# A change to a kernel

A Trainium2 kernel in raw Bass. Each change is traced through the code before it is run; then its result is given, and at the end why.

## The inputs

From the reference program:

~~~python
kernel_name = 'mk_seq_preln_d1_jaxref_r8_cdaf72'
_drawn_inputs = setup_inputs
def setup_inputs(seed: int=0):
    np.random.seed(seed)
    _w = jnp.asarray
    def _L0_attn_setup():
        import jax, jax.numpy as jnp
        import numpy as np
        E = 128
        H = 16
        HD = E // H
        MAX_REL = 20
        key = jax.random.key(seed)
        ks = jax.random.split(key, 12)
        B, S = (4, 128)
        def lin_w(k):
            return jax.random.normal(k, (E, E), dtype=jnp.float32) * (1.0 / np.sqrt(E))
        return {'hidden_states': jax.random.normal(ks[0], (B, S, E), dtype=jnp.float32), 'Wq': lin_w(ks[1]), 'bq': jnp.zeros((E,), jnp.float32), 'Wk': lin_w(ks[2]), 'bk': jnp.zeros((E,), jnp.float32), 'Wv': lin_w(ks[3]), 'bv': jnp.zeros((E,), jnp.float32), 'Wo': lin_w(ks[4]), 'bo': jnp.zeros((E,), jnp.float32), 'rel_k': jax.random.uniform(ks[5], (2 * MAX_REL + 1, HD), jnp.float32, -0.24, 0.24), 'rel_v': jax.random.uniform(ks[6], (2 * MAX_REL + 1, HD), jnp.float32, -0.24, 0.24)}
    _L0_attn_in = _L0_attn_setup()
    def _L0_ffn_setup():
        import jax, jax.numpy as jnp
        import numpy as np
        DIM = 128
        HIDDEN = 384
        SCALE = 1.0 / 127.0
        def _dequant(w_int, dtype):
            return w_int.astype(dtype) * jnp.asarray(SCALE, dtype)
        key = jax.random.key(seed)
        k_x, k_g, k_u, k_d = jax.random.split(key, 4)
        x = jax.random.normal(k_x, (4, 256, DIM), dtype=jnp.float32)
        w_gate = jax.random.randint(k_g, (HIDDEN, DIM), -127, 128, dtype=jnp.int32)
        w_up = jax.random.randint(k_u, (HIDDEN, DIM), -127, 128, dtype=jnp.int32)
        w_down = jax.random.randint(k_d, (DIM, HIDDEN), -127, 128, dtype=jnp.int32)
        return {'x': x, 'w_gate': w_gate, 'w_up': w_up, 'w_down': w_down}
    _L0_ffn_in = _L0_ffn_setup()
    _d = {'L0_attn_hidden_states': _L0_attn_in['hidden_states'], 'L0_attn_Wq': _L0_attn_in['Wq'], 'L0_attn_bq': _L0_attn_in['bq'], 'L0_attn_Wk': _L0_attn_in['Wk'], 'L0_attn_bk': _L0_attn_in['bk'], 'L0_attn_Wv': _L0_attn_in['Wv'], 'L0_attn_bv': _L0_attn_in['bv'], 'L0_attn_Wo': _L0_attn_in['Wo'], 'L0_attn_bo': _L0_attn_in['bo'], 'L0_attn_rel_k': _L0_attn_in['rel_k'], 'L0_attn_rel_v': _L0_attn_in['rel_v'], 'L0_ffn_w_gate': _L0_ffn_in['w_gate'], 'L0_ffn_w_up': _L0_ffn_in['w_up'], 'L0_ffn_w_down': _L0_ffn_in['w_down']}
    _x0 = _d['L0_attn_hidden_states']
    _d['L0_attn_hidden_states'] = jax.random.normal(jax.random.fold_in(jax.random.key(seed), 1), (16, 512, 128), dtype=_x0.dtype)
    del _x0
    return _d
def setup_inputs(seed=0):
    import zlib
    import numpy as np
    out = dict(_drawn_inputs(seed))
    spreads = {'L0_attn_bq': (0.0, 0.53),
     'L0_attn_bk': (0.0, 0.8),
     'L0_attn_bv': (0.0, 0.1),
     'L0_attn_bo': (0.0, 0.1)}
    factors = {'L0_attn_rel_k': 2.784}
    for name, (base, spread) in spreads.items():
        noise = np.random.default_rng([zlib.crc32(name.encode()), seed]).standard_normal(out[name].shape)
        drawn = base * np.exp(spread * noise) if base else spread * noise
        out[name] = jnp.asarray(drawn.astype(out[name].dtype))
    for name, factor in factors.items():
        out[name] = (out[name] * factor).astype(out[name].dtype)
    return out
~~~

## The kernel

This version passes the check below. Parts that the changes do not touch are left out, as marked.

~~~python
from contextlib import ExitStack
import numpy as np
import concourse.bass as bass
from concourse import mybir
F32 = mybir.dt.float32
BF16 = mybir.dt.bfloat16
I32 = mybir.dt.int32
ALU = mybir.AluOpType
ACT = mybir.ActivationFunctionType
AX_X, AX_XY = mybir.AxisListType.X, mybir.AxisListType.XY
ONES_BF16 = float(np.array([0x3F803F80], np.uint32).view(np.float32)[0])
P = 128
B, S, E = 16, 512, 128
H, HD = 16, 8
REL = 20
NREL = 2 * REL + 1
T = S // P
U = B * T
F = 384
FC = F // P
EPS = 1e-5
SLOTS = 6
K_SLOT = {0: (0, 3, 5), 1: (1, 4), 2: (2,)}
# ... lines 24 to 39 stand in the diff
NQ4 = 4
ZLO_0 = P + REL - QB
ZLO_W = ZLO_0 + P
ZHI_0 = -QB
ZHI_W = ZHI_0 + REL + P
EXT_0 = 176
EXT = 2 * EXT_0 + 1
VW = 2 * T * H * V16
VGW = VW + 4 * T * H
def bc(ap, axis, n):
    ap = ap.unsqueeze(axis)
    shape = list(ap.shape)
    shape[axis] = n
    return ap.to_broadcast(shape)
class At:
    def __init__(self, it, c, per, total):
        self.it, self.c, self.per, self.total = it, c, per, total
        self.fixed = isinstance(it, int)
    def plus(self, n):
        return At(self.it, self.c + n, self.per, self.total)
    def count(self, each=1, extra=0):
        return self.it * (self.per * each) + (self.c * each + extra)
    def even(self, n):
        return self.it * (self.per // (2 * n)) + self.c // (2 * n)
    def exists(self):
        return not self.fixed or 0 <= self.it * self.per + self.c < self.total
    def since(self, n):
        return not self.fixed or self.it * self.per + self.c >= n
# ... lines 68 to 75 left out
class Memory:
    def __init__(self, nc, ctx):
        self.nc, self.ctx = nc, ctx
    def sb(self, name, shape, dt=F32):
        return self.ctx.enter_context(self.nc.sbuf_tensor(name, shape, dt))
    def ps(self, name, shape, dt=F32):
        return self.ctx.enter_context(self.nc.psum_tensor(name, shape, dt))
    def sem(self, name):
        return self.ctx.enter_context(self.nc.semaphore(name))
def setup_constants(nc, m, k, d):
    s_ld, s_id, s_z, s_vg, s_v = (m.sem("su_" + n) for n in ("loaded", "pool", "zero", "values", "vector"))
    ones = m.sb("su_ones", [P, P])
# ... lines 88 to 98 left out
    def toeplitz_k(dst, width, origin):
        for j in range(QB):
            src = bass.AP(d["rkx"].tensor, EXT_0 - origin - j, [[0, SLOTS], [EXT, HD], [1, width]])
            loads.append((dst[QROW * j:QROW * j + OPR, :], src))
    def toeplitz_v(dst, nq, first):
        src = bass.AP(d["rvx"].tensor, (EXT_0 + first) * HD, [[HD, P], [1, nq * HD]])
# ... lines 105 to 119 left out
    with nc.Block() as block:
        @block.sync
        def _(sp):
            sp.wait_ge(s_z, 1)
            for dst, src in loads:
                sp.dma_start(dst, src).then_inc(s_ld, 16)
        @block.gpsimd
        def _(pool):
            n = 0
            def link(ins):
                nonlocal n
                n += 1
                ins.then_inc(s_id, 1)
                pool.wait_ge(s_id, n)
# ... lines 134 to 137 left out
            for b in range(WR):
                w = k["wmask"][b * WB * HD:(b + 1) * WB * HD, :]
                link(nc.gpsimd.affine_select(out=w, in_=ones[b * WB * HD:(b + 1) * WB * HD, 0:WB], compare_op=ALU.is_ge, fill=0.0,
                                             base=-HD * (WB - 1), pattern=[[HD, WB]], channel_multiplier=1))
                link(nc.gpsimd.affine_select(out=w, in_=w, compare_op=ALU.is_ge, fill=0.0,
# ... lines 143 to 157 stand in the diff
        @block.vector
        def _(dve):
            n = 0
            def link(ins):
                nonlocal n
                n += 1
                ins.then_inc(s_v, 1)
                dve.wait_ge(s_v, n)
# ... lines 166 to 173 stand in the diff
            link(nc.vector.tensor_scalar(z[:, ZLO_W:], z[:, ZLO_W:], rkj[:, 1:2], None, ALU.subtract))
            for part in range(PARTS):
                link(nc.vector.tensor_copy(zp[:, :], z[:, :]))
# ... lines 177 to 188 left out
                link(nc.vector.tensor_tensor(k["bv2"][:, side, :].rearrange("p (h d) -> p h d", d=HD),
                                             bvb[:, :].rearrange("p (h d) -> p h d", d=HD),
                                             bc(rvb[:, side, :], 1, H), ALU.add))
# ... lines 192 to 209 left out
        ins = nc.vector.bn_stats(tmp["st"][:, t, :], x[:, t, :])
# ... lines 211 to 213 left out
        ins = nc.vector.bn_aggr(tmp["mv"][:, t, :], tmp["st"][:, t, :])
    ins.then_inc(s_var, 1)
def inverse_deviation(nc, pool, k, tmp, at, s_var, s_eps, s_rstd):
    pool.wait_ge(s_var, at.count(1, 1))
    nc.gpsimd.tensor_tensor(tmp["std"][:, :], tmp["mv"][:, :, 1], k["eps"][:, 0:1].to_broadcast([P, T]), ALU.add).then_inc(s_eps, 1)
    pool.wait_ge(s_eps, at.count(1, 1))
    nc.gpsimd.tensor_tensor(tmp["rstd"][:, :], tmp["std"][:, :], k["root"][:, 0:1].to_broadcast([P, T]), ALU.pow).then_inc(s_rstd, 1)
def layernorm_rows(nc, x, xn, tmp):
    for t in range(T):
        ins = nc.vector.tensor_scalar(xn[:, t, :], x[:, t, :], tmp["mv"][:, t, 0:1], tmp["rstd"][:, t:t + 1],
                                      ALU.subtract, ALU.mult)
    return ins
# ... lines 226 to 237 stand in the diff
    xnT = m.sb("a_xnT", [P, S])
    QF = [m.sb(f"a_qf{p}", [P, S]) for p in range(2)]
    PB = [m.sb(f"a_parts{p}", [P, 2, PARTS, S], BF16) for p in range(2)]
    VT = k["vg"]
    VR = [m.sb(f"a_vr{p}", [P, S]) for p in range(2)]
# ... lines 243 to 249 left out
    PR = [m.ps(f"a_pr{p}", [P, 2, S]) for p in range(2)]
# ... lines 251 to 256 left out
    def at0(c):
        return At(0, c, 2, B)
    with nc.Block() as block:
        @block.sync
        def _(sp):
            def load_x(at):
                sp.dma_start(X[at.c % 2][:, :, :],
                             d["x"][bass.ds(at.count(), 1)].rearrange("o (t p) e -> p (o t) e", p=P)).then_inc(x_in[at.c % 2], 16)
            load_x(at0(0))
            load_x(at0(1))
            def step(at):
# ... lines 268 to 274 left out
                v, guard = (d[n][bass.ds(at.count(), 1)].rearrange("o p t -> p (o t)") for n in ("v", "guard"))
# ... lines 276 to 353 left out
        def _(act):
            def rows(at):
# ... lines 356 to 359 left out
            def part(at, n, part, bank):
# ... lines 361 to 403 left out
        def _(dve):
            def linker(at, done):
                def link(ins):
                    nonlocal done
                    done += 1
                    ins.then_inc(s["dv"], 1)
                    dve.wait_ge(s["dv"], at.count(NLINK, done))
# ... lines 411 to 413 left out
                def link(ins):
                    ins.then_inc(s["stats"], 1)
                    dve.wait_ge(s["stats"], at.count(1, 1))
# ... lines 417 to 426 left out
            def step(at):
# ... lines 428 to 435 left out
                nc.vector.tensor_tensor(dr[:, :], pd[:, :], db[:, 0, :], ALU.subtract).then_inc(s["dsplit"], 1)
# ... lines 437 to 451 left out
            run(dve, step, 2, B)
def stage_attend(nc, m, k, d):
# ... lines 454 to 483 stand in the diff
        return abs(t - i) <= 1
    def blocks(t, i, g):
# ... lines 486 to 497 stand in the diff
            def load_v(at):
                p = (at.c // T) % 2
                batch = bass.ds(at.it * 2 + at.c // T, 1)
                sp.dma_start(VR[p][:, :], d["v"][batch].rearrange("o p c -> (o p) c")).then_inc(v_in[p], 16)
                sp.dma_start(VG[p][:, VW:], d["guard"][batch].rearrange("o p c -> (o p) c")).then_inc(v_in[p], 16)
            def guard_rows(at):
                sp.wait_ge(s["mt_copied"], at.count(1, 1))
# ... lines 505 to 512 stand in the diff
            guard_rows(at0(0))
            def unit(at):
# ... lines 515 to 521 stand in the diff
                    sp.dma_start(d["xo"][bass.ds(at.count(1, -2), 1)].rearrange("o p c -> (o p) c"), XN[at.c % 2][:, :])\
                        .then_inc(xo_out[at.c % 2], 16)
                if at.plus(1).exists():
                    guard_rows(at.plus(1))
# ... lines 526 to 528 left out
                sp.dma_start(d["xo"][u], XN[u % 2][:, :]).then_inc(xo_out[u % 2], 16)
            for p in range(2):
# ... lines 531 to 598 stand in the diff
                v = VG[p][:, 0:VW].rearrange("p (s t h c) -> p s t h c", s=2, t=T, h=H)
                if t == 0 and at.since(1):
# ... lines 601 to 634 stand in the diff
                pe.wait_ge(s["mp_ready"], at.count(1, 1))
                nc.tensor.transpose(MIB, NP[:, :, :].rearrange("p c h -> p (c h)"), idb[:, :]).then_inc(s["mt_ready"], 1)
            def output_transposes(at):
                pe.wait_ge(s["xt_ready"], at.count(1, 1))
                for g in range(NQ4):
                    ins = nc.tensor.transpose(MI[:, g * P:(g + 1) * P], XT[:, g * P:(g + 1) * P], k["ident"][:, :])
# ... lines 641 to 658 stand in the diff
                        if c == 1:
# ... lines 660 to 695 stand in the diff
        def _(act):
            def exponentials(at, c):
# ... lines 698 to 714 stand in the diff
                    act.wait_ge(s["m_out"], at.count(16))
                nc.scalar.copy(MT[:, :], MI[0:6 * H, 0:P // 2].bitcast(BF16)).then_inc(s["mt_copied"], 1)
            def output_copy(at):
                act.wait_ge(s["pv_ready"], at.count(1, 1))
                if at.since(1):
                    act.wait_ge(s["xtt_ready"], at.count(1))
                nc.scalar.copy(XT[:, :], PV[:, :]).then_inc(s["xt_ready"], 1)
            guard_copy(at0(0))
# ... lines 723 to 731 stand in the diff
        @block.vector
# ... lines 733 to 766 stand in the diff
                dve.wait_ge(s["xtt_ready"], at.count(1, 1))
                v = MI[:, :].rearrange("p (n c) -> p n c", c=32)
                nc.vector.reciprocal(RD[:, :], v[:, :, HD]).then_inc(s["rd"], 1)
                dve.wait_ge(s["rd"], at.count(1, 1))
                if at.since(2):
                    dve.wait_ge(xo_out[at.c % 2], at.even(1) * 16)
# ... lines 773 to 798 stand in the diff
    XNT = [m.sb(f"c_xnT{p}", [P, S]) for p in range(2)]
    xn, fin, aT = m.sb("c_xn", [P, T, E]), m.sb("c_fin", [P, T, E]), m.sb("c_aT", [P, S])
    sg, hh = m.sb("c_sg", [P, FC, S]), m.sb("c_hh", [P, FC, S])
    tmp = {"st": m.sb("c_st", [P, T, 6]), "mv": m.sb("c_mv", [P, T, 2]), "std": m.sb("c_std", [P, T]),
           "rstd": m.sb("c_rstd", [P, T]), "gap": m.sb("c_gap", [P, 1])}
    pA, pT, py, po = (m.ps(f"c_p{n}", [P, S]) for n in ("a", "t", "y", "o"))
# ... lines 805 to 809 left out
    def at0(c):
        return At(0, c, 2, B)
    with nc.Block() as block:
        @block.sync
        def _(sp):
            def load(at):
                p = at.c % 2
                sp.dma_start(XA[p][:, :, :], d["xo"][bass.ds(at.count(T), T)].rearrange("t p e -> p t e")).then_inc(x_in[p], 16)
                sp.dma_start(X[p][:, :, :], d["x"][bass.ds(at.count(), 1)].rearrange("o (t p) e -> p (o t) e", p=P)).then_inc(x_in[p], 16)
            load(at0(0))
            load(at0(1))
            def step(at):
# ... lines 822 to 825 left out
                sp.dma_start(d["out"][bass.ds(at.count(), 1)].rearrange("o (t p) e -> p (o t) e", p=P), fin[:, :, :]).then_inc(s["out"], 16)
# ... lines 827 to 829 left out
        def _(pool):
            def biased(at):
                x = X[at.c % 2]
                pool.wait_ge(x_in[at.c % 2], at.even(1) * 32 + 32)
                nc.gpsimd.tensor_tensor(x[:, :, :], x[:, :, :], bc(k["bo"][:, :], 1, T), ALU.add).then_inc(s["xb"], 1)
# ... lines 835 to 928 left out
        def _(dve):
# ... lines 930 to 937 left out
                def link(ins):
                    ins.then_inc(s["dv"], 1)
                    dve.wait_ge(s["dv"], at.count(1, 1))
# ... lines 941 to 946 left out
            def hidden(at, c):
# ... lines 948 to 951 left out
                nc.vector.tensor_tensor(hh[:, c, :], sg[:, c, :], PU[(at.c * FC + c) % 2][:, :], ALU.mult).then_inc(s["hid"], 1)
            residual(at0(0))
            normalise(at0(0))
            def step(at):
# ... lines 956 to 966 left out
                nc.vector.tensor_tensor(fin[:, :, :], po[:, :].rearrange("p (t e) -> p t e", t=T), X1[at.c % 2][:, :, :],
                                        ALU.add).then_inc(s["fin"], 1)
            run(dve, step, 2, B)
def program(nc, d):
# ... lines 971 to 974 left out
    with ExitStack() as keep:
        m = Memory(nc, keep)
        k = {"ident": m.sb("ident", [P, P]), "wmask": m.sb("wmask", [P, WB]),
             "red": m.sb("red", [P, WR, V16]), "z": m.sb("z", [P, ZLO_W + ZHI_W], BF16),
             "tvd": m.sb("tvd", [P, P * HD]), "tvm": m.sb("tvm", [P, CW * HD]), "tvp": m.sb("tvp", [P, CW * HD]),
             "wq": m.sb("wq", [P, P]), "wk": m.sb("wk", [P, P]), "wv": m.sb("wv", [P, P]), "wo": m.sb("wo", [P, P]),
             "bq": m.sb("bq", [P, 1]), "bk0": m.sb("bk0", [P, 1]), "relend": m.sb("relend", [P, H]),
             "bv2": m.sb("bv2", [P, 2, P]), "bo": m.sb("bo", [P, P]), "relbd": m.sb("relbd", [P, 2, H * REL], BF16),
             "wg": m.sb("wg", [P, F]), "wu": m.sb("wu", [P, F]), "wd": m.sb("wd", [P, FC, P]),
# ... lines 984 to 991 stand in the diff
            with ExitStack() as ctx:
                stage(nc, Memory(nc, ctx), k, d)
def kernel(**inputs):
# ... lines 995 to 1001 left out
    arrays = {
# ... lines 1003 to 1007 left out
        "rkj": np.tile(rel_k[[0, NREL - 1]].T, (SLOTS, 1)),
# ... lines 1009 to 1019 left out
~~~

## The check

Each version is built for the chip and then run in the instruction-level simulator with its race detector on. The run must end, and the outputs must be finite and agree with the reference within bounds. A version can fail by a data race, a semaphore race, a deadlock, NaN or inf, wrong values, a read of memory that it has not written, or a refusal by the build. The simulator fills memory that was never written with NaN and refuses most reads of bytes that still belong to an earlier tile. The race detector takes semaphore waits and drains, with what follows from them, as order. Queue order serves between TensorE's matmuls and transposes, except in the row-tile case below; on another engine it does not order a compute instruction's write after an earlier compute instruction's read, whatever the distance. It also counts as data races, when nothing orders them, two engines on one PSUM bank and 32-partition quadrant, reads included; two matmuls from different row tiles of one tiling mode into one bank and quadrant; and two Pool instructions in which different Q7 cores both read or both write the same 16 partitions, the cores being counted from each operand's start partition. A wait on an engine's compute instruction covers its earlier compute instructions. Most reads of SBUF or PSUM bytes last written under another tensor's name are refused, padding included.

## Change 1, to the kernel above

~~~diff
--- before.py
+++ after.py
@@ -24,16 +24,20 @@
 Q_SLOT = {0: (0, 1, 2), 1: (3, 4), 2: (5,)}
 PARTS = 3
 OPR = SLOTS * HD
-GROW = 96
+HALF = 64
+HP = P // HALF
+HH = H // HP
+GROW = OPR
 DROW = GROW + 3
 ROWS = DROW + 3
 HG = 8
 NG = H // HG
 SUB = T * NG
+NBANK = 3
 QB = 2
 QROW = 64
 QROWS = QROW * (QB - 1) + OPR
-WB = 8
+WB = 4
 WR = P // (WB * HD)
 CW = -(-REL // WB) * WB
 V16 = 16
@@ -143,15 +147,10 @@
                                              base=HD * WB - 1, pattern=[[-HD, WB]], channel_multiplier=-1))
             link(nc.gpsimd.memset(k["red"][:, :, :], 0.0))
             for p in range(2):
-                nc.gpsimd.memset(k["q"][p][:, :, :].rearrange("p h t -> p (h t)").bitcast(F32), 0.0)
                 nc.gpsimd.memset(k["qd"][p][:, :, :].rearrange("p h t -> p (h t)").bitcast(F32), 0.0)
                 nc.gpsimd.memset(k["vg"][p][:, 0:VW], 0.0).then_inc(s_vg, 1)
         @block.scalar
         def _(act):
-            act.wait_ge(s_id, 1)
-            for lo, hi, value in ((0, GROW, 0.0), (GROW, P, 1.0)):
-                nc.scalar.activation(k["k"][1][lo:hi, :, :].rearrange("p h t -> p (h t)"),
-                                     ones[lo:hi, 0:1].to_broadcast([hi - lo, H * S]), ACT.Copy, scale=value)
             act.wait_ge(s_ld, 16 * len(loads))
             for dst, src in ((k["wg"][:, :], wgi[:, :]), (k["wu"][:, :], wui[:, :]), (k["wd"][:, :, :], wdi[:, :, :])):
                 nc.scalar.activation(dst, src, ACT.Copy, scale=float(np.float32(1.0 / 127.0)))
@@ -166,8 +165,9 @@
             for tile in (z, rkj, slot):
                 ins = nc.vector.memset(tile[:, :], 0.0)
             ins.then_inc(s_z, 1)
-            nc.vector.memset(k["k"][0][0:GROW, :, :], 0.0)
-            nc.vector.memset(k["k"][0][GROW:P, :, :].rearrange("p h t -> p (h t)").bitcast(F32), ONES_BF16)
+            for p in range(2):
+                nc.vector.memset(k["k"][p][:, :, :].rearrange("p h t -> p (h t)").bitcast(F32), ONES_BF16)
+                nc.vector.memset(k["q"][p][:, :, :].rearrange("p h t -> p (h t)").bitcast(F32), 0.0)
             dve.wait_ge(s_ld, 16 * len(loads))
             dve.wait_ge(s_id, 3 + 2 * WR + 1)
             link(nc.vector.tensor_scalar(z[:, 0:ZLO_W], z[:, 0:ZLO_W], rkj[:, 0:1], None, ALU.subtract))
@@ -226,12 +226,15 @@
 def load_score_operands(sp, k, d, batch, p):
     for name, dst, slots_of in (("kop", k["k"][p], K_SLOT), ("qop", k["q"][p], Q_SLOT)):
         for part, slots in slots_of.items():
-            src = d[name][bass.ds(batch, 1), part].rearrange("o (d h) t -> (o d) h t", h=H)
-            if name == "qop":
-                sp.dma_start(dst[slots[0] * HD:(slots[-1] + 1) * HD, :, :], bc(src, 0, len(slots))).then_inc(k["kq_in"][p], 16)
-            else:
-                for n in slots:
-                    sp.dma_start(dst[n * HD:(n + 1) * HD, :, :], src).then_inc(k["kq_in"][p], 16)
+            src = d[name][bass.ds(batch, 1), part].rearrange("o (d hh hp) t -> hp (o d) hh t", hp=HP, hh=HH)
+            for hp in range(HP):
+                row = HALF * hp
+                if name == "qop":
+                    sp.dma_start(dst[row + slots[0] * HD:row + (slots[-1] + 1) * HD, :, :],
+                                 bc(src[hp], 0, len(slots))).then_inc(k["kq_in"][p], 16)
+                else:
+                    for n in slots:
+                        sp.dma_start(dst[row + n * HD:row + (n + 1) * HD, :, :], src[hp]).then_inc(k["kq_in"][p], 16)
 def stage_project(nc, m, k, d):
     X = [m.sb(f"a_x{p}", [P, T, E]) for p in range(2)]
     xn = m.sb("a_xn", [P, T, E])
@@ -454,30 +457,32 @@
     K, Q, VG = k["k"], k["q"], k["vg"]
     QD = k["qd"]
     PR = [m.sb(f"b_p{p}", [P, T, H, P]) for p in range(2)]
-    WM = m.sb("b_wm", [P, 2, P // (2 * WR * WB), H, WB])
+    WM = m.sb("b_wm", [P, P // (WR * WB), H, WB])
     VR = [m.sb(f"b_vr{p}", [P, S]) for p in range(2)]
     XT = m.sb("b_xt", [P, NQ4 * P])
     XN = [m.sb(f"b_xn{p}", [P, E]) for p in range(2)]
     RD = m.sb("b_rd", [P, H])
     MX = [m.sb(f"b_mx{p}", [P, H]) for p in range(2)]
-    nm, r1, r2 = (m.sb(f"b_{n}", [P, H]) for n in ("nm", "r1", "r2"))
+    nm, r1 = (m.sb(f"b_{n}", [P, H]) for n in ("nm", "r1"))
     NP = m.sb("b_np", [P, 6, H], BF16)
     MT = m.sb("b_mt", [6 * H, P], BF16)
     idb = m.sb("b_idb", [P, P], BF16)
-    SC = [m.ps(f"b_s{p}", [P, 2, S]) for p in range(2)]
-    PA = [m.ps(f"b_a{p}", [P, S]) for p in range(2)]
+    SC = [m.ps(f"b_s{n}", [P, S]) for n in range(NBANK)]
+    PA = [m.ps(f"b_a{n}", [P, S]) for n in range(NBANK)]
     PV = m.ps("b_pv", [P, NQ4 * P])
     MI = m.ps("b_mi", [P, S])
     names = ("init", "a_ready", "a_used", "s_ready", "p_ready", "w_ready", "w_masked", "pv_ready", "xt_ready", "rd",
              "mp_ready", "mt_ready", "mt_copied", "xtt_ready", "norm", "m_out", "m_in", "xo_out0", "xo_out1",
-             "qd_ready", "v_ready", "dv", "v_in0", "v_in1")
+             "qd_ready", "v_ready", "guard", "v_in0", "v_in1")
     s = {n: m.sem("b_s_" + n) for n in names}
     v_in, xo_out = ([s[f"{n}{p}"] for p in range(2)] for n in ("v_in", "xo_out"))
     kq_in = k["kq_in"]
-    NKQ = PARTS + SLOTS
-    MCH = 6
+    NKQ = HP * (PARTS + SLOTS)
+    NGD = 4
     SCALE = float(1.0 / np.sqrt(np.float32(HD)))
     PER = 2 * T
+    LEAD = 2
+    UB = 2 * SUB
     def at0(c):
         return At(0, c, PER, U)
     def window(t, i):
@@ -486,12 +491,11 @@
         half = P // QB // 2
         near = {0: range(half * g, half * (g + 1)), -1: range(REL // QB), 1: range((P - REL) // QB, P // QB)}
         return near.get(t - i, range(0))
-    def row_heads(i, c):
-        other = (32, 48, 56, 40, 56, 24, 24, 40)
-        scores = [(2 if n // NG == i else 1) * H + len(blocks(n // NG, i, n % NG)) for n in range(SUB)]
-        work = np.cumsum([0] + [a + b for a, b in zip(scores, other)])
-        first, last = (int(round(H * w / work[-1])) for w in work[c:c + 2])
-        return range(first, last)
+    def bank_of(at, n):
+        return (at.c * UB + n) % NBANK
+    def freed(at, n):
+        n += at.c * UB
+        return at.it * (PER * UB) + (n - NBANK + 1 if n >= NBANK else 0)
     with nc.Block() as block:
         @block.sync
         def _(sp):
@@ -505,8 +509,9 @@
                 sp.dma_start(d["gt"][at.c % 2], MT[:, :]).then_inc(s["m_out"], 16)
                 sp.wait_ge(s["m_out"], at.count(16, 16))
                 p, i = (at.c // T) % 2, at.c % T
-                sp.dma_start(Q[p][GROW:ROWS, :, i * P:(i + 1) * P], d["gt"][at.c % 2].rearrange("(c h) q -> c h q", h=H))\
-                    .then_inc(s["m_in"], 16)
+                src = d["gt"][at.c % 2].rearrange("(c hh hp) q -> hp c hh q", hp=HP, hh=HH)
+                for hp in range(HP):
+                    sp.dma_start(Q[p][HALF * hp + GROW:HALF * hp + ROWS, :, i * P:(i + 1) * P], src[hp]).then_inc(s["m_in"], 16)
             load_v(at0(0))
             load_score_operands(sp, k, d, 1, 1)
             load_v(at0(T))
@@ -515,7 +520,7 @@
                 if at.c % T == 0 and at.since(T) and at.plus(T).exists():
                     sp.wait_ge(s["s_ready"], at.count(SUB))
                     load_score_operands(sp, k, d, at.it * 2 + at.c // T + 1, (at.c // T + 1) % 2)
-                    sp.wait_ge(s["w_ready"], at.count(2))
+                    sp.wait_ge(s["w_ready"], at.count(1))
                     load_v(at.plus(T))
                 if at.since(2):
                     sp.wait_ge(s["norm"], at.count(1, -1))
@@ -531,68 +536,121 @@
                 sp.wait_ge(xo_out[p], 16 * U // 2)
         @block.gpsimd
         def _(pool):
-            def unit(at):
+            def guard_parts(at):
                 p, i = (at.c // T) % 2, at.c % T
-                one = bc(k["one"][0:OPR, 0:1].to_broadcast([OPR, H]), 2, P // QB)
+                def link(n, ins):
+                    ins.then_inc(s["guard"], 1)
+                    pool.wait_ge(s["guard"], at.count(NGD, n))
+                pool.wait_ge(s["a_used"], at.count(H, H))
+                if i == 0:
+                    pool.wait_ge(v_in[p], (at.even(T) + 1) * 32)
+                if at.since(1):
+                    pool.wait_ge(s["mt_ready"], at.count(1))
+                nc.gpsimd.tensor_copy(NP[:, 3:6, :], VG[p][:, VW + T * H:VGW].rearrange("p (c t h) -> p c t h", c=3, t=T)[:, :, i, :])
+                link(1, nc.gpsimd.tensor_tensor(nm[:, :], MX[at.c % 2][:, :], VG[p][:, VW + i * H:VW + (i + 1) * H], ALU.subtract))
+                link(2, nc.gpsimd.tensor_copy(NP[:, 0, :], nm[:, :]))
+                nc.gpsimd.tensor_tensor(r1[:, :], nm[:, :], NP[:, 0, :], ALU.subtract)
+                link(3, nc.gpsimd.tensor_tensor(NP[:, 1, :], nm[:, :], NP[:, 0, :], ALU.subtract))
+                link(4, nc.gpsimd.tensor_tensor(NP[:, 2, :], r1[:, :], NP[:, 1, :], ALU.subtract))
+                nc.gpsimd.engine_nop().then_inc(s["mp_ready"], 1)
+            def query_blocks(at):
+                p, i = (at.c // T) % 2, at.c % T
                 if i == 0:
                     pool.wait_ge(kq_in[p], (at.even(T) + 1) * (16 * NKQ))
                 if at.since(2):
                     pool.wait_ge(s["s_ready"], at.count(SUB, -SUB))
                 if i == 1:
                     pool.wait_ge(s["v_ready"], at.it * 2 + (at.c // T + 1))
-                for j in range(QB):
-                    src = Q[p][0:OPR, :, i * P + j:(i + 1) * P:QB]
-                    ins = nc.gpsimd.tensor_tensor(QD[at.c % 2][QROW * j:QROW * j + OPR, :, j:P:QB], src, one, ALU.mult)
+                for hp in range(HP):
+                    one = bc(k["one"][HALF * hp:HALF * hp + OPR, 0:1].to_broadcast([OPR, HH]), 2, P // QB)
+                    for j in range(QB):
+                        src = Q[p][HALF * hp:HALF * hp + OPR, :, i * P + j:(i + 1) * P:QB]
+                        dst = QD[at.c % 2][QROW * j:QROW * j + OPR, :, :].rearrange("p (hh hp) t -> p hp hh t", hp=HP)[:, hp, :, j:P:QB]
+                        ins = nc.gpsimd.tensor_tensor(dst, src, one, ALU.mult)
                 ins.then_inc(s["qd_ready"], 1)
-                if i == 0:
-                    pool.wait_ge(s["qd_ready"], at.count(1, 1))
-                    pool.wait_ge(v_in[p], (at.even(T) + 1) * 32)
-                    for side in range(2):
-                        v = VG[p][:, side * VW // 2:(side + 1) * VW // 2].rearrange("p (t h c) -> p t h c", t=T, h=H)
-                        ins = nc.gpsimd.tensor_tensor(v[:, :, :, 0:HD], VR[p][:, :].rearrange("p (t h d) -> p t h d", t=T, h=H),
-                                                      bc(k["bv2"][:, side, :].rearrange("p (h d) -> p h d", h=H), 1, T), ALU.add)
-                    ins.then_inc(s["v_ready"], 1)
+            def values(at):
+                p = (at.c // T) % 2
+                pool.wait_ge(s["qd_ready"], at.count(1, 1))
+                pool.wait_ge(v_in[p], (at.even(T) + 1) * 32)
+                for side in range(2):
+                    v = VG[p][:, side * VW // 2:(side + 1) * VW // 2].rearrange("p (t h c) -> p t h c", t=T, h=H)
+                    ins = nc.gpsimd.tensor_tensor(v[:, :, :, 0:HD], VR[p][:, :].rearrange("p (t h d) -> p t h d", t=T, h=H),
+                                                  bc(k["bv2"][:, side, :].rearrange("p (h d) -> p h d", h=H), 1, T), ALU.add)
+                ins.then_inc(s["v_ready"], 1)
+            guard_parts(at0(0))
+            def unit(at):
+                query_blocks(at)
+                if at.c % T == 0:
+                    values(at)
+                if at.plus(1).exists():
+                    guard_parts(at.plus(1))
             run(pool, unit, PER, U)
         @block.tensor
         def _(pe):
-            def row_scores(at, heads):
+            def row_pair(at, hh, bank):
                 p, i = (at.c // T) % 2, at.c % T
-                if at.c % T == 0 and heads[0] == 0:
-                    pe.wait_ge(kq_in[p], (at.even(T) + 1) * (16 * NKQ))
-                for h in heads:
-                    if at.since(1) or h >= 2:
-                        pe.wait_ge(s["a_used"], at.count(H, h - 1))
-                    nc.tensor.matmul(PA[h % 2][:, :], Q[p][0:GROW, h, i * P:(i + 1) * P], K[p][0:GROW, h, :],
+                for hp in range(HP):
+                    r = slice(HALF * hp, HALF * hp + OPR)
+                    nc.tensor.matmul(PA[(bank + hp) % NBANK][:, :], Q[p][r, hh, i * P:(i + 1) * P], K[p][r, hh, :],
                                      start=True, stop=True).then_inc(s["a_ready"], 1)
+            def row_pair_ahead(at, hh):
+                v = at.plus(LEAD)
+                if v.c % T == 0 and hh == 0:
+                    pe.wait_ge(kq_in[(v.c // T) % 2], (v.even(T) + 1) * (16 * NKQ))
+                pe.wait_ge(s["a_used"], freed(at, 2 * hh + 1) + LEAD * H)
+                row_pair(v, hh, bank_of(at, 2 * hh))
+            def head_scores(at, c, hp, n, opens):
+                t, g, i, p = c // NG, c % NG, at.c % T, (at.c // T) % 2
+                rows = DROW if t <= i else ROWS
+                r = slice(HALF * hp, HALF * hp + rows)
+                out = SC[bank_of(at, 2 * c + n)]
+                if t == i:
+                    hhs, w, q0, col = range(HH), 32, 64 * g + 32 * n, lambda hh: (2 * hh + hp) * 32
+                elif window(t, i):
+                    hhs, w, q0, col = range(HH // NG * g, HH // NG * (g + 1)), 64, 64 * n, lambda hh: (2 * hh + hp - HG * g) * 64
+                else:
+                    hhs, w, q0, col = range(HH // NG * g, HH // NG * (g + 1)), P, 0, lambda hh: (hh - HH // NG * g) * P
+                return [(out[:, col(hh):col(hh) + w], K[p][r, hh, t * P:(t + 1) * P],
+                         Q[p][r, hh, i * P + q0:i * P + q0 + w], opens and hh == hhs[0]) for hh in hhs]
+            def both_halves(at, c, banks, opens):
+                halves = [head_scores(at, c, hp, banks[hp], opens) for hp in range(HP)]
+                for pair in zip(*halves):
+                    for o, lhs, rhs, first in pair:
+                        ins = nc.tensor.matmul(o, lhs, rhs, start=first, stop=True, skip_group_check=True)
+                return ins
+            def relative_scores(at, c):
+                t, g, i = c // NG, c % NG, at.c % T
+                if c == NG * max(i - 1, 0):
+                    pe.wait_ge(s["qd_ready"], at.count(1, 1))
+                heads, nq = (range(H), 32) if t == i else (range(HG * g, HG * g + HG), 64)
+                for b in blocks(t, i, g):
+                    x0 = (ZLO_0 if t <= i else ZLO_W + ZHI_0) + (t - i) * P - QB * b
+                    out = SC[bank_of(at, 2 * c + QB * b // nq % 2)]
+                    o = out[:, :].rearrange("p (h q) -> p h q", q=nq)[:, :, QB * b % nq:QB * b % nq + QB]
+                    ins = nc.tensor.matmul(o, k["z"][0:QROWS, x0:x0 + P],
+                                           QD[at.c % 2][0:QROWS, heads[0]:heads[-1] + 1, b * QB:(b + 1) * QB],
+                                           start=False, stop=True, skip_group_check=True)
+                return ins
             def scores(at, c):
-                t, g, i, p = c // NG, c % NG, at.c % T, (at.c // T) % 2
-                out = SC[c % 2]
-                if at.since(1) or c >= 2:
-                    pe.wait_ge(s["p_ready"], at.count(SUB, c - 1))
+                t, i = c // NG, at.c % T
+                ahead = at.plus(LEAD).exists()
+                if at.since(1) or c >= 1:
+                    pe.wait_ge(s["p_ready"], freed(at, 2 * c + 1))
                 if c == 0:
-                    pe.wait_ge(s["m_in"], at.count(16, 16))
-                rows = DROW if t <= i else ROWS
-                for h in range(H) if t == i else range(HG * g, HG * g + HG):
-                    lhs, hh = K[p][0:rows, h, t * P:(t + 1) * P], h % HG
-                    if t == i:
-                        pieces = [(n, h * 32, 32, 64 * g + 32 * n) for n in range(2)]
-                    elif window(t, i):
-                        pieces = [(n, hh * 64, 64, 64 * n) for n in range(2)]
-                    else:
-                        pieces = [(hh // 4, hh % 4 * P, P, 0)]
-                    for n, col, width, q0 in pieces:
-                        ins = nc.tensor.matmul(out[:, n, col:col + width], lhs, Q[p][0:rows, h, i * P + q0:i * P + q0 + width],
-                                               start=col == 0, stop=True, skip_group_check=True)
-                if window(t, i):
-                    if c == NG * max(i - 1, 0):
-                        pe.wait_ge(s["qd_ready"], at.count(1, 1))
-                    heads, nq = (range(H), 32) if t == i else (range(HG * g, HG * g + HG), 64)
-                    for b in blocks(t, i, g):
-                        x0 = (ZLO_0 if t <= i else ZLO_W + ZHI_0) + (t - i) * P - QB * b
-                        o = out[:, QB * b // nq % 2, :].rearrange("p (h q) -> p h q", q=nq)[:, :, QB * b % nq:QB * b % nq + QB]
-                        ins = nc.tensor.matmul(o, k["z"][0:QROWS, x0:x0 + P],
-                                               QD[at.c % 2][0:QROWS, heads[0]:heads[-1] + 1, b * QB:(b + 1) * QB],
-                                               start=False, stop=True, skip_group_check=True)
+                    pe.wait_ge(s["m_in"], at.count(32, 32))
+                if not window(t, i):
+                    if ahead:
+                        row_pair_ahead(at, c)
+                    ins = both_halves(at, c, (0, 1), True)
+                elif ahead:
+                    both_halves(at, c, (0, 1), True)
+                    row_pair_ahead(at, c)
+                    both_halves(at, c, (1, 0), False)
+                    ins = relative_scores(at, c)
+                else:
+                    both_halves(at, c, (0, 1), True)
+                    relative_scores(at, c)
+                    ins = both_halves(at, c, (1, 0), False)
                 ins.then_inc(s["s_ready"], 1)
             def value_products(at, t):
                 i, p = at.c % T, (at.c // T) % 2
@@ -601,34 +659,32 @@
                     pe.wait_ge(s["xt_ready"], at.count(1))
                 if t == 0 and i == 0:
                     pe.wait_ge(s["v_ready"], at.it * 2 + (at.c // T + 1))
-                pe.wait_ge(s["p_ready"], at.count(SUB, NG * (t + 1)))
+                pe.wait_ge(s["p_ready"], at.count(UB, 2 * NG * (t + 1)))
                 for g in range(H // NQ4):
                     for a in range(NQ4):
                         h = NQ4 * a + g
                         nc.tensor.matmul(PV[32 * a:32 * a + V16, g * P:(g + 1) * P], v[:, 0 if t <= i else 1, t, h, :],
                                          PR[at.c % 2][:, t, h, :], start=(t == 0 and g == 0), stop=True,
                                          skip_group_check=True)
-            def relative_values(at, half):
+            def relative_values(at):
                 i = at.c % T
-                for n in range(P // (2 * WB)):
-                    qb = half * P // (2 * WB) + n
-                    jobs = [(i, k["tvd"], P - WB - WB * qb)]
-                    if i > 0 and qb < CW // WB:
-                        jobs.append((i - 1, k["tvm"], CW - WB - WB * qb))
-                    if i < T - 1 and qb >= (P - CW) // WB:
-                        jobs.append((i + 1, k["tvp"], P - WB - WB * qb))
-                    r0, grp = (n % WR) * WB * HD, n // WR
-                    for j, (t, tab, q0) in enumerate(jobs):
-                        ins = nc.tensor.matmul(MI[r0:r0 + WB * HD, grp * H * WB:(grp + 1) * H * WB],
-                                               tab[:, q0 * HD:(q0 + WB) * HD], PR[at.c % 2][:, t, :, qb * WB:(qb + 1) * WB],
-                                               start=j == 0, stop=j == len(jobs) - 1)
+                jobs = [(qb, i, k["tvd"], P - WB - WB * qb) for qb in range(P // WB)]
+                if i > 0:
+                    jobs += [(qb, i - 1, k["tvm"], CW - WB - WB * qb) for qb in range(CW // WB)]
+                if i < T - 1:
+                    jobs += [(qb, i + 1, k["tvp"], P - WB - WB * qb) for qb in range((P - CW) // WB, P // WB)]
+                for n, (qb, t, tab, q0) in enumerate(jobs):
+                    r0, grp = qb % WR * WB * HD, qb // WR
+                    ins = nc.tensor.matmul(MI[r0:r0 + WB * HD, grp * H * WB:(grp + 1) * H * WB],
+                                           tab[:, q0 * HD:(q0 + WB) * HD], PR[at.c % 2][:, t, :, qb * WB:(qb + 1) * WB],
+                                           start=n < WR, stop=True, skip_group_check=True)
                 ins.then_inc(s["w_ready"], 1)
             def relative_value_sums(at):
-                pe.wait_ge(s["w_masked"], at.count(2, 2))
+                pe.wait_ge(s["w_masked"], at.count(1, 1))
                 for b in range(WR):
                     for a in range(NQ4):
                         o = PV[32 * a:32 * a + V16, :].rearrange("p (h g b q) -> p h g b q", h=NQ4, b=WR, q=WB)[:, :, :, b, :]
-                        w = WM[:, :, :, NQ4 * a:NQ4 * a + NQ4, :].rearrange("p c g h q -> p h (c g) q")
+                        w = WM[:, :, NQ4 * a:NQ4 * a + NQ4, :].rearrange("p g h q -> p h g q")
                         ins = nc.tensor.matmul(o, k["red"][:, b, :], w, start=False, stop=True, skip_group_check=True)
                 ins.then_inc(s["pv_ready"], 1)
             def guard_transpose(at):
@@ -641,18 +697,19 @@
                 ins.then_inc(s["xtt_ready"], 1)
             MIB = MI[0:6 * H, 0:P // 2].bitcast(BF16)
             pe.wait_ge(s["init"], 1)
-            row_scores(at0(0), range(H))
-            guard_transpose(at0(0))
-            row_scores(at0(1), range(H))
+            pe.wait_ge(kq_in[0], 16 * NKQ)
+            for u in range(LEAD):
+                for hh in range(HH):
+                    n = H * u + 2 * hh
+                    if n >= 2:
+                        pe.wait_ge(s["a_used"], n - 1)
+                    row_pair(at0(u), hh, n)
+                if u == 0:
+                    guard_transpose(at0(0))
             def unit(at):
                 before = at.plus(-1)
                 for c in range(SUB):
-                    heads = row_heads(at.c % T, c) if at.plus(2).exists() else ()
-                    if heads:
-                        row_scores(at.plus(2), heads[:1])
                     scores(at, c)
-                    if heads[1:]:
-                        row_scores(at.plus(2), heads[1:2])
                     if before.exists():
                         if c == 0:
                             value_products(before, T - 1)
@@ -660,36 +717,29 @@
                             if at.since(2):
                                 pe.wait_ge(s["norm"], at.count(1, -1))
                             else:
-                                pe.wait_ge(s["mt_copied"], 2)
-                            relative_values(before, 0)
+                                pe.wait_ge(s["mt_copied"], 1)
+                            relative_values(before)
                         if c == 2:
-                            pe.wait_ge(s["w_masked"], before.count(2, 1))
-                            relative_values(before, 1)
-                        if c == 3:
                             relative_value_sums(before)
-                    if c == 3 and at.plus(1).exists():
+                    if c == 2 and at.plus(1).exists():
                         if not at.since(1):
                             pe.wait_ge(s["mt_copied"], 1)
                         guard_transpose(at.plus(1))
+                    if c == 3 and before.exists():
+                        if at.plus(1).exists():
+                            pe.wait_ge(s["mt_copied"], at.count(1, 2))
+                        output_transposes(before)
                     if c == 4:
-                        if before.exists():
-                            if at.plus(1).exists():
-                                pe.wait_ge(s["mt_copied"], at.count(1, 2))
-                            output_transposes(before)
                         value_products(at, 0)
                     if c == 5:
                         value_products(at, 1)
                     if c == 7:
                         value_products(at, 2)
-                    if heads[2:]:
-                        row_scores(at.plus(2), heads[2:])
             run(pe, unit, PER, U)
             end = at0(U - 1)
             value_products(end, T - 1)
             pe.wait_ge(s["norm"], U - 1)
-            relative_values(end, 0)
-            pe.wait_ge(s["w_masked"], 2 * U - 1)
-            relative_values(end, 1)
+            relative_values(end)
             relative_value_sums(end)
             output_transposes(end)
         @block.scalar
@@ -698,17 +748,20 @@
                 t, g, i = c // NG, c % NG, at.c % T
                 act.wait_ge(s["s_ready"], at.count(SUB, c + 1))
                 if c == 0 and at.since(2):
-                    act.wait_ge(s["w_ready"], at.count(2, -2))
-                out = PR[at.c % 2][:, t, HG * g:HG * g + HG, :]
-                if t == i:
-                    src = SC[c % 2][:, :, :].rearrange("p c (h q) -> p c h q", h=H)
-                    out = PR[at.c % 2][:, t, :, 64 * g:64 * g + 64].rearrange("p h (c q) -> p c h q", c=2)
-                elif window(t, i):
-                    src = SC[c % 2][:, :, :].rearrange("p c (h q) -> p c h q", h=HG)
-                    out = out.rearrange("p h (c q) -> p c h q", c=2)
-                else:
-                    src = SC[c % 2][:, :, :].rearrange("p c (h q) -> p (c h) q", q=P)
-                nc.scalar.activation(out, src, ACT.Exp, scale=SCALE).then_inc(s["p_ready"], 1)
+                    act.wait_ge(s["w_ready"], at.count(1, -1))
+                for n in range(2):
+                    src = SC[bank_of(at, 2 * c + n)][:, :]
+                    if t == i:
+                        src = src.rearrange("p (h q) -> p h q", h=H)
+                        q0 = 64 * g + 32 * n
+                        out = PR[at.c % 2][:, t, :, q0:q0 + 32]
+                    elif window(t, i):
+                        src = src.rearrange("p (h q) -> p h q", h=HG)
+                        out = PR[at.c % 2][:, t, HG * g:HG * (g + 1), 64 * n:64 * (n + 1)]
+                    else:
+                        src = src.rearrange("p (h q) -> p h q", q=P)
+                        out = PR[at.c % 2][:, t, HG * g + n:HG * (g + 1):HP, :]
+                    nc.scalar.activation(out, src, ACT.Exp, scale=SCALE).then_inc(s["p_ready"], 1)
             def guard_copy(at):
                 act.wait_ge(s["mt_ready"], at.count(1, 1))
                 if at.since(1):
@@ -723,9 +776,9 @@
             def unit(at):
                 for c in range(SUB):
                     exponentials(at, c)
-                    if c == 3 and at.plus(-1).exists():
+                    if c == 2 and at.plus(-1).exists():
                         output_copy(at.plus(-1))
-                    if c == 3 and at.plus(1).exists():
+                    if c == 2 and at.plus(1).exists():
                         guard_copy(at.plus(1))
             run(act, unit, PER, U)
             output_copy(at0(U - 1))
@@ -733,34 +786,19 @@
         def _(dve):
             nc.vector.memset(PV[:, :], 0.0)
             nc.vector.tensor_copy(idb[:, :], k["ident"][:, :]).then_inc(s["init"], 1)
-            def row_max(at, heads):
-                for h in heads:
+            def row_max(at, hh, bank):
+                for hp in range(HP):
+                    h = 2 * hh + hp
                     dve.wait_ge(s["a_ready"], at.count(H, h + 1))
-                    nc.vector.reduce_max(MX[at.c % 2][:, h:h + 1], PA[h % 2][:, :], AX_X).then_inc(s["a_used"], 1)
-            def link(at, n, ins):
-                ins.then_inc(s["dv"], 1)
-                dve.wait_ge(s["dv"], at.count(MCH - 1, n))
-            def guard_parts(at):
-                p, i = (at.c // T) % 2, at.c % T
-                dve.wait_ge(s["a_used"], at.count(H, H))
-                if i == 0:
-                    dve.wait_ge(v_in[p], (at.even(T) + 1) * 32)
-                if at.since(1):
-                    dve.wait_ge(s["mt_ready"], at.count(1))
-                g = VG[p][:, VW + i * H:VW + (i + 1) * H]
-                nc.vector.tensor_copy(NP[:, 3:6, :], VG[p][:, VW + T * H:VGW].rearrange("p (c t h) -> p c t h", c=3, t=T)[:, :, i, :])
-                link(at, 1, nc.vector.scalar_tensor_tensor(out=nm[:, :], in0=MX[at.c % 2][:, :], scalar=-1.0, in1=g,
-                                                           op0=ALU.mult, op1=ALU.subtract))
-                link(at, 2, nc.vector.tensor_copy(NP[:, 0, :], nm[:, :]))
-                link(at, 3, nc.vector.tensor_tensor(r1[:, :], nm[:, :], NP[:, 0, :], ALU.subtract))
-                link(at, 4, nc.vector.tensor_copy(NP[:, 1, :], r1[:, :]))
-                link(at, 5, nc.vector.tensor_tensor(r2[:, :], r1[:, :], NP[:, 1, :], ALU.subtract))
-                nc.vector.tensor_copy(NP[:, 2, :], r2[:, :]).then_inc(s["mp_ready"], 1)
-            def keep_values(at, half):
-                dve.wait_ge(s["w_ready"], at.count(2, half + 1))
+                    if h == 0 and at.since(2):
+                        dve.wait_ge(s["guard"], at.count(NGD, 1 - 2 * NGD))
+                    nc.vector.tensor_reduce(MX[at.c % 2][:, h:h + 1], PA[(bank + hp) % NBANK][:, :], AX_X, ALU.max,
+                                            negate=True).then_inc(s["a_used"], 1)
+            def keep_values(at):
+                dve.wait_ge(s["w_ready"], at.count(1, 1))
                 if at.since(1):
                     dve.wait_ge(s["pv_ready"], at.count(1))
-                nc.vector.tensor_tensor(WM[:, half, :, :, :].rearrange("p g h q -> p (g h) q"),
+                nc.vector.tensor_tensor(WM[:, :, :, :].rearrange("p g h q -> p (g h) q"),
                                         MI[:, :].rearrange("p (n q) -> p n q", q=WB),
                                         bc(k["wmask"][:, :], 1, S // WB), ALU.mult).then_inc(s["w_masked"], 1)
             def normalise(at):
@@ -773,26 +811,22 @@
                 xn = XN[at.c % 2][:, :].rearrange("p (a g d) -> p g a d", a=NQ4, d=HD)
                 nc.vector.tensor_tensor(xn, MI[:, :].rearrange("p (g a c) -> p g a c", g=NQ4, a=NQ4)[:, :, :, 0:HD],
                                         bc(RD[:, :].rearrange("p (g a) -> p g a", g=NQ4), 3, HD), ALU.mult).then_inc(s["norm"], 1)
-            row_max(at0(0), range(H))
-            guard_parts(at0(0))
-            row_max(at0(1), range(H))
+            for u in range(LEAD):
+                for hh in range(HH):
+                    row_max(at0(u), hh, H * u + 2 * hh)
             def unit(at):
                 before = at.plus(-1)
-                if at.plus(1).exists():
-                    guard_parts(at.plus(1))
                 for c in range(SUB):
-                    heads = row_heads(at.c % T, c) if at.plus(2).exists() else ()
-                    row_max(at.plus(2), heads[:2])
+                    if at.plus(LEAD).exists():
+                        row_max(at.plus(LEAD), c, bank_of(at, 2 * c))
                     if before.exists():
-                        if c in (1, 2):
-                            keep_values(before, c - 1)
-                        if c == 4:
+                        if c == 1:
+                            keep_values(before)
+                        if c == 3:
                             normalise(before)
-                    row_max(at.plus(2), heads[2:])
             run(dve, unit, PER, U)
             end = at0(U - 1)
-            keep_values(end, 0)
-            keep_values(end, 1)
+            keep_values(end)
             normalise(end)
 def stage_output(nc, m, k, d):
     XA, X, X1 = ([m.sb(f"c_{n}{p}", [P, T, E]) for p in range(2)] for n in ("xa", "x", "x1"))
@@ -984,8 +1018,8 @@
              "eps": m.sb("eps", [P, 1]), "root": m.sb("root", [P, 1]), "one": m.sb("one", [P, 1]),
              "minus": m.sb("minus", [P, P], BF16),
              "kq_in": [m.sem(f"kq_in{p}") for p in range(2)],
-             "k": [m.sb(f"k{p}", [P, H, S], BF16) for p in range(2)],
-             "q": [m.sb(f"q{p}", [P, H, S], BF16) for p in range(2)],
+             "k": [m.sb(f"k{p}", [P, HH, S], BF16) for p in range(2)],
+             "q": [m.sb(f"q{p}", [P, HH, S], BF16) for p in range(2)],
              "qd": [m.sb(f"qd{p}", [P, H, P], BF16) for p in range(2)],
              "vg": [m.sb(f"vg{p}", [P, VGW]) for p in range(2)]}
         for stage in (setup_constants, stage_project, stage_attend, stage_output):
~~~

### Trace

1. Hunks in order.
- Constants: `HALF=64`, `HP=2`, `HH=8`, `GROW=48`, `DROW=51`, `ROWS=54`, `NBANK=3`, `WB=4`, so `WR=4`, `CW=20`.
- Setup: Pool and ACT fills of `q` and `k[1]` removed; DVE fills both `k` with ones and both `q` with zeros.
- `load_score_operands`: two halves, 18 DMAs on `kq_in`.
- Attend buffers: `SC` 3 banks, `PA` 3 banks, `PV`, `MI`; semaphore `guard` replaces `dv`; `NKQ=18`, `UB=16`.
- `bank_of` and `freed` replace `row_heads`.
- SP: two `m_in` DMAs per unit; `w_ready` once per unit.
- Pool: takes over `guard_parts` (`NP`, `nm`, `r1`, `MX`, `mp_ready`); `query_blocks` reads two halves.
- PE: `row_pair`, `both_halves` (rows 0.. and 64..), `relative_scores`, single `relative_values`, new schedule.
- ACT: two exponentials per chunk, `p_ready` 16 per unit.
- DVE: negated `tensor_reduce`, wait on `guard`, single `keep_values`.
- `k`, `q` shaped `[P, HH, S]`.

2. Space and counts. PSUM: 3+3+1+1 = 8 banks, exactly the limit. SBUF shrinks. Per half: K has 3+2+1 = 6 DMAs and Q has 3; times 2 is 18, equal to `NKQ`. `m_in` gains 32 per unit and PE waits `at.count(32, 32)`. These agree.

3. Bank rotation. `PER*UB` = 128 and 128 mod 3 = 2, yet `bank_of` uses only `at.c`, so the rotation restarts each trip. `freed` for c=0 of a trip: n=1 < 3 gives `it*128`, all exponentials of the previous trip. For chunk 1: n=3 gives `it*128+1`; it writes banks 2 and 0. Bank 0 was read at n=0, which is covered, and bank 2's last reader lies in the previous trip. The `SC` reuse holds. For `PA`: the prologue uses n=0..31, so its last banks are 30%3=0 and 31%3=1. Unit 0, hh=0 waits `a_used >= 0+32` and writes banks 0 and 1. hh=1 waits 33 and writes 2 and 0; reduce number 33 read bank 0. DVE uses `bank_of(at, 2*c)`, the same as PE. No overlap is left open here.

4. Pool `guard_parts`, neighbour by neighbour. `link(1)` writes `nm` and waits; `link(2)` writes `NP[:,0]` and waits. The unlinked `r1` write is followed by `link(3)`, whose wait covers the earlier instruction, so `link(4)` reads `r1` in order. Next unit: the `nm` and `r1` rewrites come after `link(4)`'s wait. `NP` is rewritten after `mt_ready >= at.count(1)`. `mp_ready` rides on `engine_nop()`, issued after the wait of `link(4)`, so all `NP` writes are complete. DVE rewrites `MX[u%2]` after `guard >= 4u-7`, which is `link(1)` of unit u-2 (4(u-2)+1). All operands start at partition 0 and are in SBUF. This part closes.

5. Pool `query_blocks`: can two instructions have different Q7 cores on the same 16 partitions? Four instructions, no wait between them, cores counted from each operand's start.
- hp0,j0: reads Q 0..47, writes QD 0..47.
- hp0,j1: reads Q 0..47, writes QD 64..111.
- hp1,j0: reads Q 64..111, writes QD 0..47.
- hp1,j1: reads Q 64..111, writes QD 64..111.
Each write range and each read range is always reached from the same start, so by cores 0-2 in the same places. Across sides, partitions 64..111 are written in one instruction and read in another, but the rule counts both-read or both-write. The following `values` waits on `qd_ready`; the following `guard_parts` has no such wait for i != 0. It reads and writes partitions 64..79 by core 4 (start 0, 128 partitions), while hp1,j1 reads and writes them by core 0. For i=1: `guard_parts(at+1)` waits `a_used >= count(H,H)` and `mt_ready >= u+1`.

6. Do those waits cover `qd_ready` of unit u? `mt_ready >= u+1` is the transpose for unit u, issued in PE unit u-1 at c=2, before any PE wait on `qd_ready >= u+1`. `a_used >= 16(u+2)` is the last reduce for unit u+1, whose matmul is `row_pair_ahead` in PE unit u-1, c=7, again before that wait. Neither covers it. The previous `guard_parts` is ordered before `query_blocks` by `link(4)`; the gap is on the other side. For u=1: `query_blocks(1)` ends with the write of QD 64..111 from start 64 (cores 0-2), and next comes `tensor_copy(NP[:, 3:6, :], VG...)` writing 64..111 by cores 4-6. Nothing orders them, and the check counts different cores both writing the same 16 partitions as a race. In the old code `values` was the only 128-partition Pool instruction, and it was fenced on both sides: `pool.wait_ge(s["qd_ready"], ...)` before it and the `v_ready` wait at `i == 1` after it. The new guard instructions have no fence against the preceding `query_blocks` when i is 1, 2 or 3. The Trainium skill, GPSIMD Engine Reference, states that consecutive Pool instructions are no barrier between cores. This is a data race on every schedule, first at unit 1.

7. PE row tiles. The Trainium skill, PSUM, warns that different row tiles may not write one bank at once. Score matmuls have 48, 51 or 54 rows starting at 0 or 64: two row tiles. Window chunk with `ahead`: `both_halves(at, c, (0, 1), True)` sends rows 0.. to bank n=0 and rows 64.. to bank n=1. Then `row_pair_ahead`, then `both_halves(at, c, (1, 0), False)` sends rows 0.. to bank n=1 and rows 64.. to bank n=0. All outputs span 128 partitions. Between the two calls stands only `pe.wait_ge(s["a_used"], ...)`. For unit 0, c=0 that is `a_used >= 32`, which follows from prologue matmuls issued before the first `both_halves`. No wait on `s_ready` or on a later `a_ready` intervenes. So bank 0 is written from row tile 0 and then from row tile 64 in one tiling mode with queue order only; the `PA` matmuls between them use the same mode. The check excludes queue order across row tiles, so this is a second race, at unit 0, c=0 (t=i=0). In the branch without `ahead`, `relative_scores` sits between the calls; its `qd_ready` wait does not follow from the first half either.

8. Remaining places. `relative_values`: `start=n < WR` opens the four quadrants (r0 = 0, 32, 64, 96) once, with 4 × 8 = 32 table columns and groups of 64 columns up to 512. Setup: `affine_select` slices of 32 partitions are linked. The count `3 + 2 * WR + 1` follows `WR`. The DVE memsets of `k` and `q` precede linked DVE instructions; the end of the setup block is left out. The first `MI` write by `relative_values` at unit 1 waits only `mt_copied >= 1`, while `guard_copy(1)` reads `MI`. That copy makes `mt_copied` 2 before `m_in` of unit 1, which PE awaits at c=0, so it is ordered.

9. Weighing. No space or operand refusal shows in the printed lines, and the counts agree, so no deadlock is forecast. Two unordered pairs exist on every schedule. First met is the swap of row tiles onto the same `SC` banks at unit 0, chunk 0; second is the Pool core conflict between `query_blocks(1)` and `guard_parts(2)`. Either is reported as a data race, and the run is expected to fail that way.

Verdict before the run: it fails with a data race (chance of passing: 10 in 100).

### Result

The version failed with a data race.

~~~text
PsumBankConflict: PSUM bank conflict (core 0): PE WRITE(b_s1) and the earlier PE WRITE(b_s1) both use PSUM bank 1, partitions 0-31, and nothing orders them: the earlier instruction is PE instruction #433 and engine PE is only synchronized with PE instructions through #417. PSUM collision: two Tensor Engine matmuls from different row tiles (stationary operands at SBUF partitions 64 and 0, tiling mode 64x128) write the same PSUM bank quadrant (partitions 0-127 and 0-127) without ordering. The PE array runs different row tiles of one tiling mode concurrently; on trn2 this is NRT error 1004 (PSUM_COLLISION) at 4 or more fp32 columns per matmul and silently wrong sums at 1-2 columns.
Prior Instruction I-2202 :  PE Matmult out=[dt.float32@b_s1_set+480:[[512, 128], [1, 32]]] in=[dt.bfloat16@q0_set+265760:[[4096, 51], [1, 32]], dt.bfloat16@k0_set+265728:[[4096, 51], [1, 128]]] start_tensor_calc=False stop_tensor_calc=True tile_size=(64, 128) tile_position=(64, 0) 
Current Instruction I-2206 :  PE Matmult out=[dt.float32@b_s1_set:[[512, 128], [1, 32]]] in=[dt.bfloat16@q0_set+32:[[4096, 51], [1, 32]], dt.bfloat16@k0_set:[[4096, 51], [1, 128]]] start_tensor_calc=False stop_tensor_calc=True tile_size=(64, 128) tile_position=(0, 0) 
  Fi
~~~

## Trying a fix

Step 7 found this: #418 to #433 are the first `both_halves`, and I-2206 at partition 0 follows I-2202 at 64 on `b_s1`. Both window branches need a completion wait before `(1, 0)`. Step 6's unfenced `guard_parts` needs `qd_ready` as well.

~~~diff
--- before.py
+++ after.py
@@ -474,5 +474,5 @@
     names = ("init", "a_ready", "a_used", "s_ready", "p_ready", "w_ready", "w_masked", "pv_ready", "xt_ready", "rd",
              "mp_ready", "mt_ready", "mt_copied", "xtt_ready", "norm", "m_out", "m_in", "xo_out0", "xo_out1",
-             "qd_ready", "v_ready", "guard", "v_in0", "v_in1")
+             "qd_ready", "v_ready", "guard", "half", "v_in0", "v_in1")
     s = {n: m.sem("b_s_" + n) for n in names}
     v_in, xo_out = ([s[f"{n}{p}"] for p in range(2)] for n in ("v_in", "xo_out"))
@@ -543,4 +543,6 @@
                     pool.wait_ge(s["guard"], at.count(NGD, n))
                 pool.wait_ge(s["a_used"], at.count(H, H))
+                if at.since(1):
+                    pool.wait_ge(s["qd_ready"], at.count(1))
                 if i == 0:
                     pool.wait_ge(v_in[p], (at.even(T) + 1) * 32)
@@ -619,4 +621,8 @@
                         ins = nc.tensor.matmul(o, lhs, rhs, start=first, stop=True, skip_group_check=True)
                 return ins
+            def wait_half(at, c):
+                def swaps(n):
+                    return sum(window(j // NG % T, j // SUB % T) for j in range(n))
+                pe.wait_ge(s["half"], at.it * swaps(PER * SUB) + swaps(at.c * SUB + c + 1))
             def relative_scores(at, c):
                 t, g, i = c // NG, c % NG, at.c % T
@@ -644,11 +650,13 @@
                     ins = both_halves(at, c, (0, 1), True)
                 elif ahead:
-                    both_halves(at, c, (0, 1), True)
+                    both_halves(at, c, (0, 1), True).then_inc(s["half"], 1)
                     row_pair_ahead(at, c)
+                    wait_half(at, c)
                     both_halves(at, c, (1, 0), False)
                     ins = relative_scores(at, c)
                 else:
-                    both_halves(at, c, (0, 1), True)
+                    both_halves(at, c, (0, 1), True).then_inc(s["half"], 1)
                     relative_scores(at, c)
+                    wait_half(at, c)
                     ins = both_halves(at, c, (1, 0), False)
                 ins.then_inc(s["s_ready"], 1)
~~~

`half` rises on the last matmul of each first half, so its wait covers all sixteen or eight before the row tiles swap banks. Window chunks number 4, 6, 6, 4 per batch, 40 per trip, which `swaps` counts. The Pool wait asks only for the preceding unit's blocks, so it closes no cycle. The remaining risks are the left-out `run`, with the bank rotation at its seams, and a later fault in setup or values. Chance of passing: 73 in 100.

The patched version passed the check.

The run confirms that the patched version as a whole passes in the simulator; it was not run on a chip. It cures the fault. The swap to `(1, 0)` now waits for the first half to complete, which gives up the overlap across that seam. The new `qd_ready` wait gives up the overlap of `guard_parts` with the preceding `query_blocks`. Neither that wait nor the branch without `ahead` was tested alone. The left-out `run` is named as a risk.

## Why change 1 failed

The rule that decides the case comes from the check, and the Trainium skill, PSUM, agrees: software must order two writes of one bank and quadrant from different row tiles of one tiling mode, because queue order between matmuls does not. The earlier kernel started every score matmul at partition 0, so all its writers of a bank shared one row tile and queue order sufficed.

On a chip an actual overlap raises error 1004 by that page; whether these two calls overlap there is not run.

The trace in hindsight. Steps 7 and 9 decided it, step 9 by ranking this fault first. Step 7 followed bank 0, written by row tile 0 and then 64; the message reports the mirror pair on bank 1, tile 64 and then tile 0, which comes one matmul earlier because hp=0 is issued first. The result bears out that `a_used >= 32` does not cover the first call. Step 6's Pool race and step 7's branch without `ahead` have no message of their own: the patched version orders both, and neither was run alone. Step 3 rested on the left-out `run` for its trip numbering, and step 8 on the left-out end of the setup block.

To carry over. When a change splits matmuls over row tiles, list for each PSUM bank and quadrant the row tile of every writer in issue order. Wherever the row tile changes within one tiling mode, find a wait or a drain that follows from completion of the earlier tile's last matmul into that bank and quadrant.
